# A change to a kernel

A Trainium2 kernel in Tile. Each change is traced through the code before it is run; then its result is given, and at the end why.

## The kernel

This version passes the check below.

~~~python
import math
from contextlib import ExitStack
import numpy as np
import concourse.bass as bass
import concourse.tile as tile
from concourse import mybir
from concourse.masks import make_identity
from concourse._compat import with_exitstack
F32 = mybir.dt.float32
BF16 = mybir.dt.bfloat16
I32 = mybir.dt.int32
AF = mybir.ActivationFunctionType
ALU = mybir.AluOpType
AX = mybir.AxisListType
PSUM = bass.MemoryType.PSUM
DRAM = bass.MemoryType.DRAM
P = 128
H, D = 16, 16
NG, HG = 4, 4
E = H * D
NE, TOP_K = 8, 2
FF = 1024
NBUCKET, MAX_DIST = 80, 200
CH = 512
NEAR = 2
EDGE = (NEAR + 1) * P - 1
STRIP = 2 * EDGE + 2
WIN = (2 * NEAR + 1) * P
FAR_ROW, SHIFT_ROW = D, D + 8
EPS = 1e-5
META = 5
M_TOK, M_PL, M_W = E, E + 1, E + 3
FAR_AWAY = 1 << 20
FULL, GRAN = 3, 256
def bucket_of(rel):
    rel = np.asarray(rel, np.int32)
    nb = NBUCKET // 2
    exact = nb // 2
    dist = np.abs(rel)
    large = np.log(np.maximum(dist, 1).astype(np.float32) / np.float32(exact))
    large = large / np.float32(math.log(MAX_DIST / exact)) * np.float32(nb - exact)
    large = np.minimum((np.float32(exact) + large).astype(np.int32), nb - 1)
    return (rel > 0) * nb + np.where(dist < exact, dist, large)
def capacity(tokens):
    return max(int(1.25 * (tokens * TOP_K / NE)), 4)
def fallback_rows(tokens):
    return max(-(-(tokens - capacity(tokens)) // P) * P, P)
@with_exitstack
def tile_attention_moe(
    ctx: ExitStack,
    tc: tile.TileContext,
    x: bass.AP,
    wq: bass.AP,
    wk: bass.AP,
    wv: bass.AP,
    wo: bass.AP,
    bq: bass.AP,
    kcl: bass.AP,
    kcr: bass.AP,
    bv: bass.AP,
    gru_w: bass.AP,
    gru_b: bass.AP,
    gru_c: bass.AP,
    rel: bass.AP,
    wr: bass.AP,
    w1: bass.AP,
    b1: bass.AP,
    w2: bass.AP,
    b2: bass.AP,
    fw1: bass.AP,
    fw2: bass.AP,
    fb2: bass.AP,
    out: bass.AP,
):
    nc = tc.nc
    B, N, _ = x.shape
    T = B * N
    NI = N // P
    NCH = N // CH
    IPC = CH // P
    NK = E // P
    NF = FF // P
    CAP = capacity(T)
    assert CAP % P == 0 and N % CH == 0
    FB0 = NE * CAP
    ROWS = FB0 + fallback_rows(T)
    NT = T // P
    keep = ctx.enter_context(tc.tile_pool(name="keep", bufs=1))
    dram = ctx.enter_context(tc.tile_pool(name="dram", bufs=1, space=DRAM))
    xd = dram.tile([ROWS, E + META], F32, name="xd")
    yd = dram.tile([FB0 + 1, E], F32, name="yd")
    ident = keep.tile([P, P], F32, name="ident")
    make_identity(nc, ident)
    slot_i = [keep.tile([P, NT], I32, name=f"slot_i{k}") for k in range(TOP_K)]
    counts = keep.tile([P, NE + 1], I32, name="counts")
    neghalf = keep.tile([P, NI], F32, name="neghalf")
    nc.vector.memset(neghalf, -0.5)
    def layernorm(ypool, ys, outs, tag):
        n = len(ys)
        mv = ypool.tile([P, n, 2], F32, tag=f"mv{tag}", name="mv")
        for t, y in enumerate(ys):
            st = ypool.tile([P, 6], F32, tag=f"st{tag}", name="st")
            nc.vector.bn_stats(st, y)
            nc.vector.bn_aggr(mv[:, t, :], st)
        rstd = ypool.tile([P, n], F32, tag=f"rstd{tag}", name="rstd")
        nc.vector.tensor_scalar(rstd, mv[:, :, 1], EPS, None, ALU.add)
        rs = ypool.tile([P, n], F32, tag=f"rs{tag}", name="rs")
        nc.gpsimd.tensor_tensor(rs, rstd, neghalf[:, :n], ALU.pow)
        for t, (y, o) in enumerate(zip(ys, outs)):
            nc.vector.tensor_scalar(
                o, y, mv[:, t, 0:1], rs[:, t : t + 1], ALU.subtract, ALU.mult
            )
    with ExitStack() as at:
        cst = at.enter_context(tc.tile_pool(name="cst", bufs=1))
        perb = at.enter_context(tc.tile_pool(name="perb", bufs=2))
        once = at.enter_context(tc.tile_pool(name="once", bufs=1))
        work = at.enter_context(tc.tile_pool(name="work", bufs=2))
        rt = at.enter_context(tc.tile_pool(name="rt", bufs=1))
        ps_s = at.enter_context(tc.tile_pool(name="ps_s", bufs=2, space=PSUM))
        ps_1 = at.enter_context(tc.tile_pool(name="ps_1", bufs=3, space=PSUM))
        ps_o = at.enter_context(tc.tile_pool(name="ps_o", bufs=1, space=PSUM))
        def bank(name):
            return ps_1.tile([P, CH], F32, tag="bank", name=name)
        def load_x(b):
            xt = perb.tile([P, NI, E + META], F32, tag="xt", name=f"xt{b}")
            nc.sync.dma_start(
                out=xt[:, :, :E], in_=x[b].rearrange("(t p) e -> p t e", p=P)
            )
            return xt
        xt_first = load_x(0)
        wq_sb = cst.tile([P, NK, NG * P], F32, name="wq_sb")
        wk_sb = cst.tile([P, NK, NG * P], F32, name="wk_sb")
        wv_sb = cst.tile([P, NK, E], F32, name="wv_sb")
        wo_sb = cst.tile([P, NG, E], F32, name="wo_sb")
        wr_sb = cst.tile([P, NK, NE], F32, name="wr_sb")
        for sb, src in ((wq_sb, wq), (wk_sb, wk), (wv_sb, wv), (wo_sb, wo), (wr_sb, wr)):
            nc.sync.dma_start(out=sb, in_=src.rearrange("(k p) m -> p k m", p=P))
        bq_sb = cst.tile([P, NG], F32, name="bq_sb")
        nc.sync.dma_start(out=bq_sb, in_=bq)
        kcl_sb = cst.tile([9, NG * P], F32, name="kcl_sb")
        nc.sync.dma_start(out=kcl_sb, in_=kcl)
        kcr_sb = cst.tile([9, N], F32, name="kcr_sb")
        nc.sync.dma_start(out=kcr_sb, in_=kcr)
        bv_sb = cst.tile([P, E], F32, name="bv_sb")
        nc.sync.dma_start(out=bv_sb, in_=bv.to_broadcast([P, E]))
        gc_sb = cst.tile([P, H], F32, name="gc_sb")
        nc.sync.dma_start(out=gc_sb, in_=gru_c.to_broadcast([P, H]))
        gb_ld = cst.tile([P, 2, 4], F32, name="gb_ld")
        nc.sync.dma_start(
            out=gb_ld.rearrange("p g o -> p (g o)"), in_=gru_b.to_broadcast([P, 8])
        )
        gw_ld = cst.tile([P, 2, 4], F32, name="gw_ld")
        nc.sync.dma_start(out=gw_ld.rearrange("p g o -> p (g o)"), in_=gru_w)
        scale = 1.0 / math.sqrt(D)
        nc.vector.tensor_scalar(wq_sb, wq_sb, scale, None, ALU.mult)
        nc.vector.tensor_scalar(bq_sb, bq_sb, scale, None, ALU.mult)
        gs = cst.tile([P, 2], F32, name="gs")
        nc.vector.tensor_reduce(gs, gw_ld, AX.X, ALU.add)
        gb = cst.tile([P, 2], F32, name="gb")
        nc.vector.tensor_reduce(gb, gb_ld, AX.X, ALU.add)
        wg = cst.tile([P, NK, H, 2], F32, name="wg")
        nc.vector.tensor_copy(
            wg.rearrange("p k h g -> p (k h) g"),
            gs.unsqueeze(1).to_broadcast([P, NK * H, 2]),
        )
        for base, sign in ((0, 1), (D - 1, -1)):
            nc.gpsimd.affine_select(
                out=wg, in_=wg, compare_op=ALU.is_ge, fill=0.0, base=base,
                pattern=[[sign * P, NK], [-sign * D, H], [0, 2]], channel_multiplier=sign,
            )
        anti = cst.tile([P, P], F32, name="anti")
        nc.gpsimd.memset(anti, 0.0)
        nc.gpsimd.affine_select(
            out=anti, in_=anti, compare_op=ALU.not_equal, fill=1.0, base=-(P - 1),
            pattern=[[1, P]], channel_multiplier=1,
        )
        ones = cst.tile([P, P], F32, name="ones")
        nc.gpsimd.memset(ones, 1.0)
        later = cst.tile([P, P], F32, name="later")
        nc.gpsimd.memset(later, -1.0)
        nc.gpsimd.affine_select(
            out=later, in_=later, compare_op=ALU.is_gt, fill=0.0, base=0,
            pattern=[[-1, P]], channel_multiplier=1,
        )
        sel = cst.tile([P, HG, 32], F32, name="sel")
        nc.gpsimd.memset(sel, 0.0)
        nc.gpsimd.affine_select(
            out=sel, in_=sel, compare_op=ALU.not_equal, fill=1.0, base=-D,
            pattern=[[-32, HG], [0, 32]], channel_multiplier=1,
        )
        rank = cst.tile([P, NE], F32, name="rank")
        nc.gpsimd.iota(
            rank, pattern=[[-1, NE]], base=NE, channel_multiplier=0,
            allow_small_or_imprecise_dtypes=True,
        )
        stripd = dram.tile([H, STRIP], F32, name="stripd")
        bias = cst.tile([P, H, WIN], F32, name="bias")
        emb = work.tile([NBUCKET, H], F32, tag="osb", name="emb")
        nc.sync.dma_start(out=emb, in_=rel)
        pe = bank("pe")
        nc.tensor.transpose(pe[:H, :NBUCKET], emb, ident[:NBUCKET, :NBUCKET])
        embT = work.tile([H, NBUCKET], F32, tag="qT", name="embT")
        nc.vector.tensor_copy(embT, pe[:H, :NBUCKET])
        strip = work.tile([H, STRIP], F32, tag="kT", name="strip")
        buckets = bucket_of(np.arange(STRIP) - EDGE)
        cuts = [0, *(np.flatnonzero(np.diff(buckets)) + 1), STRIP]
        for lo, hi in zip(cuts[:-1], cuts[1:]):
            bk = int(buckets[lo])
            nc.vector.tensor_copy(
                strip[:, int(lo) : int(hi)],
                embT[:, bk : bk + 1].to_broadcast([H, int(hi - lo)]),
            )
        nc.sync.dma_start(out=stripd, in_=strip)
        sd = stripd[:, :]
        nc.sync.dma_start(
            out=bias,
            in_=bass.AP(sd.tensor, sd.offset, [[1, P], [STRIP, H], [1, WIN]]),
        )
        far = bucket_of(np.arange(NEAR * P + 1, N))
        farn = bucket_of(-np.arange(NEAR * P + 1, N))
        assert len(set(far)) == 1 and len(set(farn)) == 1
        cfar = cst.tile([P, 2, H], F32, name="cfar")
        for s, bk in enumerate((int(farn[0]), int(far[0]))):
            nc.sync.dma_start(out=cfar[:, s, :], in_=rel[bk : bk + 1, :].to_broadcast([P, H]))
        farw = cst.tile([P, NI, H, NI], F32, name="farw")
        nc.gpsimd.memset(farw, 0.0)
        for i in range(NI):
            for s, (lo, hi) in enumerate(((0, i - NEAR), (i + NEAR + 1, NI))):
                if hi > lo:
                    nc.gpsimd.tensor_copy(
                        farw[:, i, :, lo:hi],
                        cfar[:, s, :].unsqueeze(2).to_broadcast([P, H, hi - lo]),
                    )
        a_rows = [cst.tile([P, IPC, HG, 32], F32, name=f"a_rows{i}") for i in range(2)]
        m_rows = [cst.tile([P, IPC, HG, 32], F32, name=f"m_rows{i}") for i in range(2)]
        for t in (*a_rows, *m_rows):
            nc.gpsimd.memset(t, 0.0)
        incl = [cst.tile([P, NE + 1, NI], F32, name=f"incl{i}") for i in range(2)]
        o_acc = ps_o.tile([P, CH], F32, name="o_acc")
        nc.vector.memset(o_acc, 0.0)
        zero = cst.tile([P, 1, E + META], F32, name="zero")
        nc.gpsimd.memset(zero, 0.0)
        def clear(rows):
            per, width = rows.shape[0] // P, rows.shape[1]
            spread = rows.rearrange("(p n) e -> p n e", p=P)
            for lo in range(0, per, 32):
                n = min(32, per - lo)
                nc.sync.dma_start(
                    out=spread[:, lo : lo + n, :],
                    in_=zero[:, :, :width].to_broadcast([P, n, width]),
                )
        clear(xd)
        nc.sync.dma_start(out=yd[0:1, :], in_=zero[0:1, 0, :E])
        number = cst.tile([P, NI], F32, name="number")
        nc.gpsimd.iota(
            number, pattern=[[P, NI]], base=0, channel_multiplier=1,
            allow_small_or_imprecise_dtypes=True,
        )
        def prologue(b, xt):
            xT = once.tile([P, NK, N], F32, tag="xT", name=f"xT{b}")
            for k in range(NK):
                for c in range(NCH):
                    pt = bank("pt")
                    for i in range(IPC):
                        nc.tensor.transpose(
                            pt[:, i * P : (i + 1) * P],
                            xt[:, c * IPC + i, k * P : (k + 1) * P],
                            ident,
                        )
                    nc.scalar.copy(xT[:, k, c * CH : (c + 1) * CH], pt)
            pg = bank("pg")
            pgv = pg[:, : NI * 2 * H].rearrange("p (t m) -> p t m", t=NI)
            for t in range(NI):
                for k in range(NK):
                    nc.tensor.matmul(
                        pgv[:, t, :],
                        xT[:, k, t * P : (t + 1) * P],
                        wg[:, k].rearrange("p h g -> p (h g)"),
                        start=(k == 0),
                        stop=(k == NK - 1),
                    )
            z = work.tile([P, NI * H, 2], F32, tag="qT", name="z")
            nc.vector.tensor_tensor(
                z,
                pg[:, : NI * 2 * H].rearrange("p (m g) -> p m g", g=2),
                gb.unsqueeze(1).to_broadcast([P, NI * H, 2]),
                ALU.add,
            )
            nc.scalar.activation(z, z, AF.Tanh, scale=0.5)
            nc.vector.tensor_scalar(z, z, 0.5, 0.5, ALU.mult, ALU.add)
            g = rt.tile([P, NI, H], F32, tag="g", name="g", bufs=2)
            nc.vector.tensor_tensor(
                g,
                z[:, :, 1].rearrange("p (t h) -> p t h", t=NI),
                gc_sb.unsqueeze(1).to_broadcast([P, NI, H]),
                ALU.mult,
            )
            gf = g.rearrange("p t h -> p (t h)")
            nc.vector.scalar_tensor_tensor(gf, gf, 1.0, z[:, :, 0], ALU.subtract, ALU.mult)
            nc.vector.tensor_scalar(gf, gf, 2.0, None, ALU.add)
            pr = bank("pr")
            nc.tensor.matmul(pr[:, : NI * H], anti, gf, start=True, stop=True)
            grev = rt.tile([P, NI, H], F32, tag="grev", name="grev", bufs=2)
            nc.vector.tensor_copy(grev.rearrange("p t h -> p (t h)"), pr[:, : NI * H])
            v = perb.tile([P, NI, H, D + 1], F32, tag="v", name=f"v{b}")
            nc.gpsimd.memset(v[:, :, :, D : D + 1], 1.0)
            for j in range(0, NI, 2):
                pv = bank("pv")
                pvv = pv.rearrange("p (j e) -> p j e", j=2)
                for jj in range(2):
                    for k in range(NK):
                        nc.tensor.matmul(
                            pvv[:, jj, :],
                            xT[:, k, (j + jj) * P : (j + jj + 1) * P],
                            wv_sb[:, k, :],
                            start=(k == 0),
                            stop=(k == NK - 1),
                        )
                for jj in range(2):
                    nc.vector.tensor_tensor(
                        v[:, j + jj, :, 0:D],
                        pvv[:, jj, :].rearrange("p (h d) -> p h d", h=H),
                        bv_sb.rearrange("p (h d) -> p h d", h=H),
                        ALU.add,
                    )
            return xT, g, grev, v
        def attend(b, xT, g, grev, v):
            oT = once.tile([P, NG, N], F32, tag="oT", name=f"oT{b}")
            for hg in range(NG):
                hs = slice(hg * HG, (hg + 1) * HG)
                cols = slice(hg * P, (hg + 1) * P)
                kT = work.tile([P, N], F32, tag="kT", name=f"kT{b}_{hg}")
                for c in range(NCH):
                    cs = slice(c * CH, (c + 1) * CH)
                    pk = bank("pk")
                    for k in range(NK):
                        nc.tensor.matmul(
                            pk, wk_sb[:, k, cols], xT[:, k, cs], start=(k == 0), stop=False
                        )
                    nc.tensor.matmul(
                        pk, kcl_sb[:, cols], kcr_sb[:, cs], start=False, stop=True
                    )
                    nc.scalar.copy(kT[:, cs], pk)
                kb = work.tile([P, N], BF16, tag="kb", name=f"kb{b}_{hg}")
                nc.gpsimd.tensor_copy(kb, kT)
                biasb = work.tile([P, HG, WIN], BF16, tag="biasb", name=f"biasb{b}_{hg}")
                nc.gpsimd.tensor_copy(biasb, bias[:, hs, :])
                for c in range(NCH):
                    cs = slice(c * CH, (c + 1) * CH)
                    n = (b * NG + hg) * NCH + c
                    is_ = slice(c * IPC, (c + 1) * IPC)
                    dg = work.tile([P, IPC, HG, P], F32, tag="dg", name=f"dg{n}")
                    nc.gpsimd.tensor_tensor(
                        dg,
                        anti.unsqueeze(1).unsqueeze(1).to_broadcast([P, IPC, HG, P]),
                        grev[:, is_, hs].unsqueeze(3).to_broadcast([P, IPC, HG, P]),
                        ALU.mult,
                    )
                    dgb = work.tile([P, IPC, HG, P], BF16, tag="dgb", name=f"dgb{n}")
                    nc.gpsimd.tensor_copy(dgb, dg)
                    ar = a_rows[n % 2]
                    nc.vector.tensor_tensor(
                        ar[:, :, :, FAR_ROW : FAR_ROW + NI],
                        farw[:, is_, hs, :],
                        g[:, is_, hs].unsqueeze(3).to_broadcast([P, IPC, HG, NI]),
                        ALU.mult,
                    )
                    pq = bank("pq")
                    for k in range(NK):
                        nc.tensor.matmul(
                            pq, wq_sb[:, k, cols], xT[:, k, cs], start=(k == 0), stop=False
                        )
                    for i in range(IPC):
                        nc.tensor.matmul(
                            pq[:, i * P : (i + 1) * P],
                            ar[:, i].rearrange("p h m -> p (h m)"),
                            ident,
                            start=False,
                            stop=(i == IPC - 1),
                        )
                    qT = work.tile([P, CH], F32, tag="qT", name=f"qT{n}")
                    nc.scalar.activation(
                        qT, pq, AF.Identity, bias=bq_sb[:, hg : hg + 1], scale=1.0
                    )
                    qb = work.tile([P, CH], BF16, tag="qb", name=f"qb{n}")
                    nc.gpsimd.tensor_copy(qb, qT)
                    mh = work.tile([P, IPC, HG, NCH], F32, tag="mh", name=f"mh{n}")
                    for i in range(IPC):
                        qi = c * IPC + i
                        for hh in range(HG):
                            rows = slice(hh * 32, (hh + 1) * 32)
                            for kc in range(NCH):
                                lo = max(qi - NEAR, kc * IPC)
                                hi = min(qi + NEAR + 1, (kc + 1) * IPC)
                                pm = bank("pm")
                                nc.tensor.matmul(
                                    pm,
                                    qb[rows, i * P : (i + 1) * P],
                                    kb[rows, kc * CH : (kc + 1) * CH],
                                    start=True,
                                    stop=(hi <= lo),
                                )
                                if hi > lo:
                                    nc.tensor.matmul(
                                        pm[:, (lo - kc * IPC) * P : (hi - kc * IPC) * P],
                                        dgb[:, i, hh, :],
                                        biasb[
                                            :, hh,
                                            (lo - qi + NEAR) * P : (hi - qi + NEAR) * P,
                                        ],
                                        start=False,
                                        stop=True,
                                    )
                                nc.vector.tensor_reduce(
                                    mh[:, i, hh, kc : kc + 1], pm, AX.X, ALU.max
                                )
                    mr = m_rows[n % 2]
                    nc.vector.tensor_reduce(
                        mr[:, :, :, SHIFT_ROW], mh, AX.X, ALU.max, negate=True
                    )
                    pmr = bank("pmr")
                    for i in range(IPC):
                        nc.tensor.matmul(
                            pmr[:, i * P : (i + 1) * P],
                            mr[:, i].rearrange("p h m -> p (h m)"),
                            ident,
                            start=True,
                            stop=True,
                        )
                    nc.vector.tensor_tensor(qT, qT, pmr, ALU.add)
                    for j in range(NI):
                        lo = max(j - NEAR, c * IPC)
                        hi = min(j + NEAR + 1, (c + 1) * IPC)
                        for h0 in range(0, HG, 2):
                            sc = ps_s.tile([P, 2, CH], F32, tag="sc", name=f"sc{n}_{j}")
                            for hh in range(h0, h0 + 2):
                                rows = slice(hh * 32, (hh + 1) * 32)
                                nc.tensor.matmul(
                                    sc[:, hh - h0, :],
                                    kT[rows, j * P : (j + 1) * P],
                                    qT[rows, :],
                                    start=True,
                                    stop=(hi <= lo),
                                )
                            for hh in range(h0, h0 + 2):
                                for i in range(lo, hi):
                                    ii = i - c * IPC
                                    d = j - i + NEAR
                                    nc.tensor.matmul(
                                        sc[:, hh - h0, ii * P : (ii + 1) * P],
                                        bias[:, hg * HG + hh, d * P : (d + 1) * P],
                                        dg[:, ii, hh, :],
                                        start=False,
                                        stop=(i == hi - 1),
                                    )
                            pr_ = work.tile(
                                [P, 2, CH], F32, tag="pr", name=f"pr{n}_{j}"
                            )
                            nc.scalar.activation(pr_, sc, AF.Exp)
                            for hh in range(h0, h0 + 2):
                                nc.tensor.matmul(
                                    o_acc[hh * 32 : hh * 32 + D + 1, :],
                                    v[:, j, hg * HG + hh, :],
                                    pr_[:, hh - h0, :],
                                    start=(j == 0),
                                    stop=(j == NI - 1),
                                )
                    osb = work.tile([P, CH], F32, tag="osb", name=f"osb{n}")
                    nc.scalar.copy(osb, o_acc)
                    pb = bank("pb")
                    nc.tensor.matmul(
                        pb, sel.rearrange("p h m -> p (h m)"), osb, start=True, stop=True
                    )
                    rec = work.tile([P, CH], F32, tag="rec", name=f"rec{n}", bufs=1)
                    nc.vector.reciprocal(rec, pb)
                    nc.vector.tensor_tensor(oT[:, hg, cs], osb, rec, ALU.mult)
            return oT
        def epilogue(b, xt, oT):
            for t in range(NI):
                po = bank("po")
                for hg in range(NG):
                    nc.tensor.matmul(
                        po[:, :E],
                        oT[:, hg, t * P : (t + 1) * P],
                        wo_sb[:, hg, :],
                        start=(hg == 0),
                        stop=(hg == NG - 1),
                    )
                nc.vector.tensor_tensor(xt[:, t, :E], xt[:, t, :E], po[:, :E], ALU.add)
            rows = [xt[:, t, :E] for t in range(NI)]
            layernorm(rt, rows, rows, "a")
            pl = ps_1.tile([P, NI, NE], F32, tag="bank", name="pl")
            for t in range(NI):
                px = bank("px")
                for k in range(NK):
                    nc.tensor.transpose(
                        px[:, k * P : (k + 1) * P], xt[:, t, k * P : (k + 1) * P], ident
                    )
                x1T = work.tile([P, NK, P], F32, tag="x1T", name=f"x1T{b}_{t}")
                nc.vector.tensor_copy(x1T.rearrange("p k t -> p (k t)"), px[:, : NK * P])
                for k in range(NK):
                    nc.tensor.matmul(
                        pl[:, t, :], x1T[:, k, :], wr_sb[:, k, :],
                        start=(k == 0), stop=(k == NK - 1),
                    )
            def small(tag, *shape):
                return rt.tile([P, *shape], F32, tag=tag, name=f"{tag}{b}")
            def over_e(a):
                return a.unsqueeze(2).to_broadcast([P, NI, NE])
            rank_b = rank.unsqueeze(1).to_broadcast([P, NI, NE])
            pp = small("pp", NI, NE)
            mx = small("mx", NI)
            nc.vector.tensor_reduce(mx, pl, AX.X, ALU.max)
            nc.vector.tensor_tensor(pp, pl, over_e(mx), ALU.subtract)
            nc.scalar.activation(pp, pp, AF.Exp)
            nc.vector.tensor_reduce(mx, pp, AX.X, ALU.add)
            nc.vector.reciprocal(mx, mx)
            nc.vector.tensor_tensor(pp, pp, over_e(mx), ALU.mult)
            oh, top = [], []
            for k in range(TOP_K):
                m = small(f"top{k}", NI)
                nc.vector.tensor_reduce(m, pp, AX.X, ALU.max)
                o = small(f"oh{k}", NI, NE)
                nc.vector.tensor_tensor(o, pp, over_e(m), ALU.is_equal)
                nc.vector.tensor_tensor(o, o, rank_b, ALU.mult)
                first = small(f"first{k}", NI)
                nc.vector.tensor_reduce(first, o, AX.X, ALU.max)
                nc.vector.tensor_tensor(o, rank_b, over_e(first), ALU.is_equal)
                if k + 1 < TOP_K:
                    nc.vector.scalar_tensor_tensor(pp, o, -2.0, pp, ALU.mult, ALU.add)
                oh.append(o)
                top.append(m)
            both = small("both", NI)
            nc.vector.tensor_tensor(both, top[0], top[1], ALU.add)
            nc.vector.tensor_scalar(both, both, 1e-9, None, ALU.max)
            nc.vector.reciprocal(both, both)
            match = small("match", NE, NI)
            nc.vector.tensor_tensor(
                match, oh[0].rearrange("p t e -> p e t"), oh[1].rearrange("p t e -> p e t"),
                ALU.add,
            )
            stay = small("stay", NI)
            nc.vector.memset(stay, 1.0)
            place = small("place", NI, NE)
            now, before = incl[b % 2], incl[(b + 1) % 2]
            def count(e, who):
                nc.vector.tensor_tensor_scan(
                    now[:, e, :], ones[:, :NI], who,
                    before[:, e, NI - 1 : NI] if b else 0.0,
                    ALU.mult, ALU.add,
                )
                pc = bank("pc")[:, :NI]
                nc.tensor.matmul(pc, ones, now[:, e, :], start=True, stop=False)
                nc.tensor.matmul(pc, later, who, start=False, stop=True)
                return pc
            for e in range(NE):
                who = small("who", NI)
                nc.vector.tensor_tensor(who, match[:, e, :], stay, ALU.mult)
                pc = count(e, who)
                nc.vector.tensor_scalar(
                    place[:, :, e], pc, float(e * CAP - 1), None, ALU.add
                )
                spill = small("spill", NI)
                nc.vector.scalar_tensor_tensor(
                    spill, pc, float(CAP), who, ALU.is_gt, ALU.mult
                )
                nc.vector.tensor_tensor(stay, stay, spill, ALU.subtract)
            fell = small("fell", NI)
            nc.vector.tensor_scalar(fell, stay, -1.0, 1.0, ALU.mult, ALU.add)
            pc = count(NE, fell)
            if b == B - 1:
                pf = bank("pf")[:, : NE + 1]
                nc.tensor.matmul(pf, ones, now[:, :, NI - 1], start=True, stop=True)
                nc.vector.tensor_copy(counts, pf)
            fbrow = small("fbrow", NI)
            nc.vector.tensor_scalar(fbrow, pc, float(FB0 - 1), None, ALU.add)
            ts = slice(b * NI, (b + 1) * NI)
            for k in range(TOP_K):
                nc.vector.tensor_tensor(oh[k], oh[k], place, ALU.mult)
                s = small(f"s{k}", NI)
                nc.vector.tensor_reduce(s, oh[k], AX.X, ALU.add)
                diff = small(f"diff{k}", NI)
                nc.vector.tensor_tensor(diff, fbrow, s, ALU.subtract)
                nc.vector.tensor_tensor(diff, diff, fell, ALU.mult)
                nc.vector.tensor_tensor(s, s, diff, ALU.add)
                nc.vector.tensor_copy(slot_i[k][:, ts], s)
                nc.vector.tensor_scalar(xt[:, :, M_PL + k], s, 1.0, None, ALU.add)
                nc.vector.tensor_tensor(top[k], top[k], both, ALU.mult)
                nc.vector.tensor_tensor(xt[:, :, M_W + k], top[k], stay, ALU.mult)
            nc.vector.tensor_tensor(xt[:, :, M_W], xt[:, :, M_W], fell, ALU.add)
            nc.vector.tensor_scalar(
                xt[:, :, M_TOK], number, float(b * N), None, ALU.add
            )
            for t in range(NI):
                col = b * NI + t
                for k in range(TOP_K):
                    nc.gpsimd.indirect_dma_start(
                        out=xd[:, :],
                        out_offset=bass.IndirectOffsetOnAxis(
                            ap=slot_i[k][:, col : col + 1], axis=0
                        ),
                        in_=xt[:, t, :],
                        in_offset=None,
                    )
        xt = xt_first
        ready = prologue(0, xt)
        for b in range(B):
            following = load_x(b + 1) if b + 1 < B else None
            oT = attend(b, *ready)
            if b == 0:
                clear(yd[1:, :])
            if following is not None:
                ready = prologue(b + 1, following)
            epilogue(b, xt, oT)
            xt = following
    with ExitStack() as ex:
        wpool = ex.enter_context(tc.tile_pool(name="wpool", bufs=2))
        tok = ex.enter_context(tc.tile_pool(name="tok", bufs=3))
        hid = ex.enter_context(tc.tile_pool(name="hid", bufs=2))
        sm = ex.enter_context(tc.tile_pool(name="sm", bufs=3))
        ps_t = ex.enter_context(tc.tile_pool(name="ps_t", bufs=2, space=PSUM))
        ps_h = ex.enter_context(tc.tile_pool(name="ps_h", bufs=4, space=PSUM))
        ps_y = ex.enter_context(tc.tile_pool(name="ps_y", bufs=2, space=PSUM))
        b1_sb = wpool.tile([P, NE + 1, NF], F32, name="b1_sb", bufs=1)
        nc.sync.dma_start(out=b1_sb, in_=b1)
        place1 = wpool.tile([P, IPC], F32, name="place1", bufs=1)
        nc.gpsimd.iota(
            place1, pattern=[[P, IPC]], base=1, channel_multiplier=1,
            allow_small_or_imprecise_dtypes=True,
        )
        of = out.rearrange("b n e -> (b n) e")
        def load_rows(row, size):
            xs = tok.tile([P, IPC, E + META], F32, tag="xs", name=f"xs{row}")
            nc.sync.dma_start(
                out=xs[:, : size // P, :],
                in_=xd[row : row + size, :].rearrange("(t p) e -> p t e", p=P),
            )
            return xs
        def chunk(e, row, size, xs, w1_sb, w2_sb, b2_sb):
            n = size // P
            xsT = hid.tile([P, NK, CH], F32, tag="xsT", name=f"xsT{row}")
            for k in range(NK):
                pt = ps_t.tile([P, CH], F32, tag="pt", name=f"pt{row}_{k}")
                for t in range(n):
                    nc.tensor.transpose(
                        pt[:, t * P : (t + 1) * P], xs[:, t, k * P : (k + 1) * P], ident
                    )
                nc.scalar.copy(xsT[:, k, :size], pt[:, :size])
            def small(tag, dt=F32):
                return sm.tile([P, IPC], dt, tag=tag, name=f"{tag}{row}")[:, :n]
            ends = []
            for k in range(TOP_K):
                end = small(f"end{k}")
                nc.vector.scalar_tensor_tensor(
                    end, xs[:, :n, M_PL + k], float(row), place1[:, :n],
                    ALU.subtract, ALU.is_equal,
                )
                if e < NE:
                    nc.vector.scalar_tensor_tensor(
                        end, xs[:, :n, M_PL + 1 - k], float(e * CAP), end,
                        ALU.is_le, ALU.mult,
                    )
                ends.append(end)
            end = ends[0]
            if e < NE:
                end = small("end")
                nc.vector.tensor_tensor(end, ends[0], ends[1], ALU.add)
            dst = small("dst")
            nc.vector.scalar_tensor_tensor(
                dst, end, -float(FAR_AWAY), xs[:, :n, M_TOK], ALU.mult, ALU.add
            )
            nc.vector.tensor_scalar(dst, dst, float(FAR_AWAY), None, ALU.add)
            dst_i = small("dst_i", I32)
            nc.vector.tensor_copy(dst_i, dst)
            if e < NE:
                def pick(tag, a, b_):
                    t0, t1 = small(tag), small(tag + "t")
                    nc.vector.tensor_tensor(t0, ends[0], a, ALU.mult)
                    nc.vector.tensor_tensor(t1, ends[1], b_, ALU.mult)
                    nc.vector.tensor_tensor(t0, t0, t1, ALU.add)
                    return t0
                oth = pick("oth", xs[:, :n, M_PL + 1], xs[:, :n, M_PL])
                oth_i = small("oth_i", I32)
                nc.vector.tensor_copy(oth_i, oth)
                w_oth = pick("w_oth", xs[:, :n, M_W + 1], xs[:, :n, M_W])
                w_own = pick("w_own", xs[:, :n, M_W], xs[:, :n, M_W + 1])
                for t in range(n):
                    gy = sm.tile([P, E], F32, tag="gy", name=f"gy{row}_{t}", bufs=4)
                    nc.gpsimd.indirect_dma_start(
                        out=gy,
                        out_offset=None,
                        in_=yd[:, :],
                        in_offset=bass.IndirectOffsetOnAxis(ap=oth_i[:, t : t + 1], axis=0),
                    )
                    nc.vector.scalar_tensor_tensor(
                        xs[:, t, :E], gy, w_oth[:, t : t + 1], xs[:, t, :E],
                        ALU.mult, ALU.add,
                    )
            hT = hid.tile([P, NF, CH], F32, tag="hT", name=f"hT{row}")
            for f in range(NF):
                ph = ps_h.tile([P, CH], F32, tag="ph", name=f"ph{row}_{f}")
                for k in range(NK):
                    nc.tensor.matmul(
                        ph[:, :size],
                        w1_sb[:, k, f * P : (f + 1) * P],
                        xsT[:, k, :size],
                        start=(k == 0),
                        stop=(k == NK - 1),
                    )
                nc.scalar.activation(
                    hT[:, f, :size], ph[:, :size], AF.Gelu, bias=b1_sb[:, e, f : f + 1],
                    scale=1.0,
                )
            ys = tok.tile([P, IPC, E], F32, tag="ys", name=f"ys{row}")
            for t in range(n):
                py = ps_y.tile([P, E], F32, tag="py", name=f"py{row}_{t}")
                for f in range(NF):
                    nc.tensor.matmul(
                        py,
                        hT[:, f, t * P : (t + 1) * P],
                        w2_sb[:, f, :],
                        start=(f == 0),
                        stop=(f == NF - 1),
                    )
                nc.vector.tensor_tensor(ys[:, t, :], py, b2_sb, ALU.add)
                if e < NE - 1:
                    r = row + 1 + t * P
                    nc.sync.dma_start(out=yd[r : r + P, :], in_=ys[:, t, :])
                o = tok.tile([P, E], F32, tag="o", name=f"o{row}_{t}", bufs=4)
                if e < NE:
                    nc.vector.scalar_tensor_tensor(
                        o, ys[:, t, :], w_own[:, t : t + 1], xs[:, t, :E],
                        ALU.mult, ALU.add,
                    )
                else:
                    nc.vector.tensor_tensor(o, ys[:, t, :], xs[:, t, :E], ALU.add)
                layernorm(sm, [o], [o], "f")
                nc.gpsimd.indirect_dma_start(
                    out=of,
                    out_offset=bass.IndirectOffsetOnAxis(ap=dst_i[:, t : t + 1], axis=0),
                    in_=o,
                    in_offset=None,
                    bounds_check=T - 1,
                    oob_is_err=False,
                )
        def weights(e, s1, s2, sb):
            w1_sb = wpool.tile([P, NK, FF], F32, tag="w1", name=f"w1_{e}")
            w2_sb = wpool.tile([P, NF, E], F32, tag="w2", name=f"w2_{e}")
            b2_sb = wpool.tile([P, E], F32, tag="b2", name=f"b2_{e}")
            nc.scalar.dma_start(out=w1_sb, in_=s1.rearrange("(k p) f -> p k f", p=P))
            nc.scalar.dma_start(out=w2_sb, in_=s2.rearrange("(f p) e -> p f e", p=P))
            nc.scalar.dma_start(out=b2_sb, in_=sb.to_broadcast([P, E]))
            return w1_sb, w2_sb, b2_sb
        def expert_weights(e):
            if e < NE:
                return weights(e, w1[e], w2[e], b2[e : e + 1, :])
            return weights(NE, fw1, fw2, fb2)
        chunks = []
        for e in range(NE + 1):
            row, end = (e * CAP, (e + 1) * CAP) if e < NE else (FB0, ROWS)
            first = row
            while row < end:
                big = row - first < FULL * CH if e < NE else row > first
                size = min(CH if big else GRAN, end - row)
                chunks.append((e, row - first, row, size))
                row += size
        ws, ahead = expert_weights(0), None
        xs = load_rows(*chunks[0][2:])
        for n, (e, off, row, size) in enumerate(chunks):
            if off == 0:
                count = nc.values_load(counts[0:1, e : e + 1])
                if e:
                    ws = ahead
            following = load_rows(*chunks[n + 1][2:]) if n + 1 < len(chunks) else None
            with tc.If(count > off):
                chunk(e, row, size, xs, *ws)
            if off == 0 and e < NE:
                ahead = expert_weights(e + 1)
            xs = following
def laid_out(inputs):
    i = {k.split("_", 2)[2] if k.startswith("L0_") else k: np.asarray(v) for k, v in inputs.items()}
    def padded(wT):
        w = np.zeros((E, H, 32), wT.dtype)
        w[:, :, :D] = wT.reshape(E, H, D)
        return w.reshape(E, H * 32)
    n = i["hidden_states"].shape[1]
    bq = np.zeros((NG, HG, 32), i["bq"].dtype)
    bq[:, :, :D] = i["bq"].reshape(NG, HG, D)
    wo = np.zeros((H, 32, E), i["Wo"].dtype)
    wo[:, :D] = i["Wo"].T.reshape(H, D, E)
    wo[0, D] = i["bo"]
    kcl = np.zeros((9, H, 32), i["bk"].dtype)
    kcr = np.zeros((9, n), i["bk"].dtype)
    for r in range(n // P):
        kcl[r, :, FAR_ROW + r] = 1
        kcr[r, r * P : (r + 1) * P] = 1
    kcl[8, :, :D] = i["bk"].reshape(H, D)
    kcl[8, :, SHIFT_ROW] = 1
    kcr[8] = 1
    b1 = np.concatenate([i["b1"], i["fb1"][None]]).reshape(NE + 1, FF // P, P)
    laid = {
        "x": i["hidden_states"],
        "wq": padded(i["Wq"].T),
        "wk": padded(i["Wk"].T),
        "wv": i["Wv"].T,
        "wo": wo.reshape(H * 32, E),
        "bq": bq.reshape(NG, P).T,
        "kcl": kcl.reshape(9, H * 32),
        "kcr": kcr,
        "bv": i["bv"][None],
        "gru_w": np.tile(i["gru_W"].T, (P // D, 1)),
        "gru_b": i["gru_b"][None],
        "gru_c": i["gru_const"].reshape(1, H),
        "rel": i["rel_embed"],
        "wr": i["Wr"].T,
        "w1": i["W1"],
        "b1": b1.transpose(2, 0, 1),
        "w2": i["W2"],
        "b2": i["b2"],
        "fw1": i["fw1"],
        "fw2": i["fw2"],
        "fb2": i["fb2"][None],
    }
    return {f"in_{k}_dram": np.ascontiguousarray(v) for k, v in laid.items()}
def kernel(**inputs):
    import concourse.bacc as _bacc
    import concourse.tile as _tile
    from concourse.bass_utils import run_bass_kernel_spmd as _run
    nc = _bacc.Bacc("TRN2", target_bir_lowering=False, num_devices=1)
    arrays = laid_out(inputs)
    args = [
        nc.dram_tensor(name, a.shape, mybir.dt.from_np(a.dtype), kind="ExternalInput").ap()
        for name, a in arrays.items()
    ]
    shape = arrays["in_x_dram"].shape
    args.append(nc.dram_tensor("out_0_dram", shape, F32, kind="ExternalOutput").ap())
    with _tile.TileContext(nc) as tc:
        tile_attention_moe(tc, *args)
    r = _run(nc, [arrays], core_ids=[0])
    return r.results[0]["out_0_dram"]
~~~

## The check

Each version is built for the chip and then run in the instruction-level simulator with its race detector on. The run must end, and the outputs must be finite and agree with the reference within bounds. A version can fail by a data race, a semaphore race, a deadlock, NaN or inf, wrong values, a read of memory that it has not written, or a refusal by the build. The simulator fills memory that was never written with NaN and refuses most reads of bytes that still belong to an earlier tile. Tile gives a tile its slot at its first write; tiles of one tag take their slots in the order in which the code first writes them, while other ready work may be reordered; a deadlock over slots is found when the kernel is built.

## Change 1, to the kernel above

~~~diff
--- before.py
+++ after.py
@@ -615,7 +615,7 @@
             xt = following
     with ExitStack() as ex:
         wpool = ex.enter_context(tc.tile_pool(name="wpool", bufs=2))
-        tok = ex.enter_context(tc.tile_pool(name="tok", bufs=3))
+        tok = ex.enter_context(tc.tile_pool(name="tok", bufs=4))
         hid = ex.enter_context(tc.tile_pool(name="hid", bufs=2))
         sm = ex.enter_context(tc.tile_pool(name="sm", bufs=3))
         ps_t = ex.enter_context(tc.tile_pool(name="ps_t", bufs=2, space=PSUM))
@@ -755,28 +755,34 @@
             if e < NE:
                 return weights(e, w1[e], w2[e], b2[e : e + 1, :])
             return weights(NE, fw1, fw2, fb2)
-        chunks = []
+        def some_chunks(e, off, limit, size, count, xs, ws):
+            row = (e * CAP if e < NE else FB0) + off
+            with tc.If(count > off):
+                then = None
+                if off + size < limit:
+                    size2 = min(GRAN if e < NE else CH, limit - off - size)
+                    then = load_rows(row + size, size2)
+                chunk(e, row, size, xs, *ws)
+                if then is not None:
+                    some_chunks(e, off + size, limit, size2, count, then, ws)
+        ws = expert_weights(0)
+        xs = load_rows(0, CH)
         for e in range(NE + 1):
-            row, end = (e * CAP, (e + 1) * CAP) if e < NE else (FB0, ROWS)
-            first = row
-            while row < end:
-                big = row - first < FULL * CH if e < NE else row > first
-                size = min(CH if big else GRAN, end - row)
-                chunks.append((e, row - first, row, size))
-                row += size
-        ws, ahead = expert_weights(0), None
-        xs = load_rows(*chunks[0][2:])
-        for n, (e, off, row, size) in enumerate(chunks):
-            if off == 0:
-                count = nc.values_load(counts[0:1, e : e + 1])
-                if e:
-                    ws = ahead
-            following = load_rows(*chunks[n + 1][2:]) if n + 1 < len(chunks) else None
-            with tc.If(count > off):
-                chunk(e, row, size, xs, *ws)
-            if off == 0 and e < NE:
-                ahead = expert_weights(e + 1)
-            xs = following
+            count = nc.values_load(counts[0:1, e : e + 1])
+            if e == NE:
+                some_chunks(e, 0, ROWS - FB0, GRAN, count, xs, ws)
+                break
+            for c in range(FULL):
+                last = c == FULL - 1
+                then = load_rows(e * CAP + (c + 1) * CH, GRAN if last else CH)
+                if last:
+                    first = load_rows((e + 1) * CAP, CH if e + 1 < NE else GRAN)
+                chunk(e, e * CAP + c * CH, CH, xs, *ws)
+                if c == 0:
+                    ahead = expert_weights(e + 1)
+                xs = then
+            some_chunks(e, FULL * CH, CAP, GRAN, count, xs, ws)
+            ws, xs = ahead, first
 def laid_out(inputs):
     i = {k.split("_", 2)[2] if k.startswith("L0_") else k: np.asarray(v) for k, v in inputs.items()}
     def padded(wT):
~~~

### Trace

1. The hunks, in order.
 - `tok` goes from `bufs=3` to `bufs=4`. This touches tags `xs` and `ys`; tag `o` keeps its own `bufs=4`.
 - The flat `chunks` list is removed, and with it one `tc.If(count > off)` around each chunk.
 - `some_chunks` is added. It recurses inside `tc.If`, loads the next `xs` tile, runs `chunk`, then nests.
 - The main loop now runs `FULL` = 3 chunks of 512 rows with no `If`, then calls `some_chunks`. `first` carries the next expert's first tile.
 - `ahead = expert_weights(e + 1)` stays after the expert's first chunk, now under `c == 0`.

2. Shapes. `kcr` uses row 8 for the bias and rows 0 to 7 for key tiles, which points to N = 1024. B is not printed. Then CAP = int(1.25·2·1024·B/8) = 320·B, and `CAP % P == 0` needs B even. With B = 8, T = 8192, CAP = 2560, FB0 = 20480, `fallback_rows` = 5632 and ROWS = 26112. B = 4 would give CAP = 1280, less than FULL·CH = 1536, and three full chunks would cross into the next expert. The mean load T·2/8 is 2048 at B = 8, and FULL = 3 fits that size. The drawn shape is left out, so B = 8 is taken.

3. Row coverage for e = 0. The unconditional rows are 0, 512 and 1024, each of 512. At c = 0, `then = load_rows(512, 512)`. At c = 1 it is `load_rows(1024, 512)`. At c = 2 it is `load_rows(1536, 256)`. `some_chunks` has off = 1536, limit 2560, and covers 1536, 1792, 2048 and 2304, each of 256. The last has 2304+256 = 2560, not below the limit, so nothing more is loaded. The old list gave the same seven chunks. Every loaded size equals the size that `chunk` consumes.

4. Last trips. For e = 7, c = 2, `first = load_rows(20480, GRAN)` matches the fallback's first size of 256. The fallback then takes min(512, 5632−256 = 5376), so ten chunks of 512 and one of 256: 256+5120+256 = 5632. The last row is ROWS exactly. For e = 7 the `then` load ends at 19456+256 = 19712, inside `xd`. No access leaves the tensor.

5. Does an unconditional chunk give bad values when `count` is below 1536? `clear(xd)` writes zeros to every row before the scatter. An empty row has M_PL = 0, so `(0 - row) == place1` compares a number at or below zero with at least 1, giving 0. Then `dst` = FAR_AWAY = 1048576, beyond `bounds_check=T - 1`, and `oob_is_err=False` drops it. `oth` is 0, so the gather takes the zeroed `yd[0]`. The layernorm has EPS, so even a constant row stays finite. The stray rows written to `yd` belong to empty slots that no token names. Values hold.

6. Could a gather read a `yd` row that is not computed yet? `ends[k]` is multiplied by `other <= e*CAP`, so only an earlier expert is named, and otherwise index 0 is used. Earlier experts precede in code. A row of an earlier expert sits below that expert's count, so its guarded chunk ran: the nested guards test the same `count > off`, and off rises, so an inner true implies an outer true. Nesting loses no chunk.

7. Order on memory. The removed guards also separated blocks. Now `chunk` at c = 0 and c = 1 share one block. The gather reads `yd[:, :]` and the stores write `yd[r : r + P, :]`, both through tracked accesses, so Tile places waits for them. The two output scatters have disjoint token rows or dropped indices, and name the same `of`, also tracked. The skill page "DMA: Bandwidth & Descriptors" says that only a full completion semaphore orders dependent DMAs; those waits are Tile's here.

8. Weights. At e, `ws` is live; `ahead` needs the second slot of w1, w2 and b2. The old holder is expert e−1, whose last reader is inside `some_chunks(e-1)`, earlier in code. At e = NE the loop breaks with `ws` = set 8, loaded at e = 7. Two slots serve.

9. Slots of `xs` outside the guards. At c = 2 the live tiles are the current one, `then` (G0) and `first` (F): three of four. The next expert's c = 0 load needs one more while F is current, and the G tiles have had their last readers. Slots come from a free pool, so F may keep its place while others turn over.

10. Slots inside the nest. At level 0, G0 and F are live and G1 is loaded. At level 1, `chunk(G0)` is complete in code and G2 is loaded while G1 and F are live. By last reader, three are live at any depth. The question is whether G0, written outside the `If`, can be released inside it. Should a release wait for the end of the block that wrote the tile, then G0, F, G1 and G2 hold all four slots when G3 is wanted, and the twelve-deep fallback is worse. A release depends on all accessors of the tile, and the readers of G0 lie in level 0's `chunk`, ahead of the nested `If`. The placement of releases across an `If` is not printed. By the accessors the slots come free; the risk stays open.

11. Space. One more `xs` is 4·261·4 = 4176 bytes, one more `ys` is 4096. The phase holds about 35 KiB of weights, 40 KiB in `hid`, and about 37 KiB in `tok`, far below the limit. PSUM pools do not change: 2+4+2 = 8 banks.

12. Weighing. Rows, values, weights and DRAM order close. The riskiest new access is the `load_rows` inside a nested guard, closed by the last read of the previous level's tile in `chunk(e, row, size, xs, *ws)` before the recursion. The rival is a build deadlock over tag `xs` if releases wait for an enclosing block. The forecast leans narrowly to a pass.

Verdict before the run: it passes the check (chance of passing: 57 in 100).

### Result

The version deadlocked.

~~~text
DeadlockException: Deadlock detected!
Tile w1_2_26733 (needed by I-26736, InstDMACopy from kernel.py::750) is waiting for a slot of tag 'w1' of pool 'wpool' (bufs=2); all of that tag's slots are held by w1_0_25365, w1_1_25579.
Tile w2_2_26734 (needed by I-26737, InstDMACopy from kernel.py::751) is waiting for a slot of tag 'w2' of pool 'wpool' (bufs=2); all of that tag's slots are held by w2_0_25366, w2_1_25580.
Tile b2_2_26735 (needed by I-26738, InstDMACopy from kernel.py::752) is waiting for a slot of tag 'b2' of pool 'wpool' (bufs=2); all of that tag's slots are held by b2_0_25367, b2_1_25581.
Tile xs1792_25986 (needed by I-25985, BassTileConditionalBlock from kernel.py::760) is waiting for a slot of tag 'xs' of pool 'tok' (bufs=4); only 2 of that tag's slots are held (by xs1536_25784, xs2560_25786), but this control-flow block can't start until as many are free as its body uses.
If the tiles on a line above must be live at the same time, raise bufs= for their tag or give some of them another tag.
  line 843, in kernel: with _tile.TileContext(nc) as tc:
~~~

## Trying a fix

Step 10's rival reading is the fault. xs1536 is G0 and xs2560 is F, leaving two of four slots. The block at line 760 needs three, for xs1792, xs2048 and xs2304. It cannot start, so w1_0, w2_0 and b2_0 stay held. The fallback nest needs twelve.

~~~diff
--- before.py
+++ after.py
@@ -631,5 +631,7 @@
         of = out.rearrange("b n e -> (b n) e")
         def load_rows(row, size):
-            xs = tok.tile([P, IPC, E + META], F32, tag="xs", name=f"xs{row}")
+            xs = tok.tile(
+                [P, IPC, E + META], F32, tag="xs", name=f"xs{row}", bufs=12
+            )
             nc.sync.dma_start(
                 out=xs[:, : size // P, :],
~~~

An expert needs five slots: F, G0 and three inside. The fallback needs one outside and eleven inside, exactly twelve. Loads stay ahead of their chunks. Eight more tiles of 4176 bytes add about 33 KiB, bringing the phase to about 155 KiB plus small tiles, within 208 KiB. The weights free once each nest can start. Nested blocks may still meet a slot rule on another tag, or a race that the deadlock hid; a pass is somewhat likelier. Chance of passing: 66 in 100.

The patched version passed the check.

The run confirms that more `xs` slots let the build and the check complete; it does not show that twelve is the least count, and it was not run on a chip. The patch cures the fault, keeps each load ahead of its chunk, and gives up SBUF space. The count is fixed for this nest depth. "about 155 KiB" is too high: step 11's 35 + 40 + 37 plus 33 is about 145. Step 10's rival has the right count but not the rule of the message: it put the stall at G3 with all four slots held, while the message has the block waiting at its start with two held.

## Why change 1 failed

A `tc.If` block is scheduled as one discrete unit, and by the build's message it starts only with free slots for what its body uses. A tile written before the block and read in it, or after it by work that has to wait for the block, keeps its slot while the block waits. Slots that come free within the body can serve again: the fallback nest writes tag `ys` twelve times, and the patched version passes with four `ys` slots. The passing kernel called `load_rows` outside every `If`, so no body needed an `xs` slot.

On a chip. The build stops while the instructions are being ordered, so no program exists and nothing reaches a chip.

The trace in hindsight. Step 10 named the right rival count and then set it aside with "By the accessors the slots come free". That held G0 to be releasable inside the nest, although its reader is part of the block that has yet to start. G1's reader also sits in a further nested block. Its "three are live at any depth" counts by code order alone; with each tile held across the block that reads it, an expert's nest needs five.

Step 12 repeated the error by calling the read in `chunk(e, row, size, xs, *ws)` the closing line. Step 8 holds: the patched version passes with two slots for each weight tag. Step 10 rightly thought the fallback worse. The tile names in the message confirm step 2's CAP.

To carry over. When tiles are first written inside a `tc.If` block, count for each tag the tiles that its whole body, nested blocks included, first writes, and keep a tile that is read in an inner block live across that block. If tiles of the tag written before the block are still to be used in or after it, a count of at most `bufs` minus those tiles is enough; if there are none, slots that come free within the body can serve again.
